# A change to a kernel

A Trainium2 kernel in raw Bass. Each change is traced through the code before it is run; then its result is given, and at the end why.

## The inputs

From the reference program:

~~~python
kernel_name = 'mk_gps_d1_gnn_r32_342e00'
~~~

The reference program's inputs, by name, type and shape:

~~~text
x: float32 [3125, 256]
src: int32 [53125]
dst: int32 [53125]
edge_attr_128: float32 [53125, 128]
L0_gnn_u: float32 [64, 64]
L0_gnn_W1: float32 [384, 512]
L0_gnn_b1: float32 [512]
L0_gnn_W2: float32 [512, 128]
L0_gnn_b2: float32 [128]
L0_gnn_W3: float32 [448, 1024]
L0_gnn_b3: float32 [1024]
L0_gnn_W4: float32 [1024, 256]
L0_gnn_b4: float32 [256]
L0_gnn_gamma: float32 [256]
L0_gnn_beta: float32 [256]
L0_mix_Wqkv: float32 [768, 256]
L0_mix_bqkv: float32 [768]
L0_mix_Wproj: float32 [256, 256]
L0_mix_bproj: float32 [256]
L0_mix_temperature: float32 [1, 8, 1, 1]
L0_ffn_gate_w: float32 [256, 16]
L0_ffn_gate_b: float32 [16]
L0_ffn_w1: float32 [16, 256, 512]
L0_ffn_b1: float32 [16, 512]
L0_ffn_w2: float32 [16, 512, 256]
L0_ffn_b2: float32 [16, 256]
L0_ffn_gamma: float32 [256]
L0_ffn_beta: float32 [256]
~~~

## The kernel

This version passes the check below. Parts that the changes do not touch are left out, as marked.

~~~python
import concourse.bass as bass
from concourse import mybir
from contextlib import ExitStack
F32 = mybir.dt.float32
F32R = mybir.dt.float32r
BF16 = mybir.dt.bfloat16
I32 = mybir.dt.int32
U32 = mybir.dt.uint32
ALU = mybir.AluOpType
ACT = mybir.ActivationFunctionType
X = mybir.AxisListType.X
P = 128
N = 3125
D = 256
ED = 128
HID = 512
E = 53125
NT = (N + P - 1) // P
LAST = N - (NT - 1) * P
ET = E // P
EL = E - ET * P
G = 5
# ... lines 23 to 29 stand in the diff
NF = 16 * HD
FT = HD + HQ + 1
TW = 64
assert FT <= TW and 2 * TW == P
FB = NF // P
VW = HD + 1
FH = 4 * D
NE = 16
FE = 512
MT = (2 * N + NE * (P - 1)) // P
DEEP = 4
SET = 2
CAP = N + P
assert MT % DEEP == 0 and NE % SET == 0
SCALE = float(HD) ** 0.25
# ... lines 45 to 50 left out
    return bass.AP(tensor=ap.tensor, offset=ap.offset + start, ap=[[0, n], [1, width]])
class Chain:
    def __init__(self, eng, sem, turn, per):
        self.eng, self.sem, self.start, self.per, self.n = eng, sem, turn * per, per, 0
    def __call__(self, ins):
        self.n += 1
        assert self.n <= self.per
        ins.then_inc(self.sem, 1)
        self.eng.wait_ge(self.sem, self.start + self.n)
    def end(self):
        assert self.n == self.per, (self.n, self.per)
def each_tile(eng, body):
    body(0, 0, 0, P, P)
    body(1, 0, 1, P, P)
    half = NT // 2
# ... lines 66 to 71 left out
def known(t, least):
    return not isinstance(t, int) or t >= least
def known_before(t, end):
    return not isinstance(t, int) or t < end
def tile_rows(t):
    return LAST if isinstance(t, int) and t == NT - 1 else P
def carry_wait(eng, carrier):
    eng.sem_inc(carrier, 1)
class Memory:
    def __init__(self, nc, tag):
        self.nc, self.tag, self.ctx, self.sems = nc, tag, ExitStack(), []
# ... lines 83 to 87 left out
    def sb(self, name, shape, dt=F32):
        return self.ctx.enter_context(self.nc.sbuf_tensor(self.tag + name, shape, dt))
    def ps(self, name, shape):
        return self.ctx.enter_context(self.nc.psum_tensor(self.tag + name, shape, F32))
    def sem(self, name):
        self.sems.append(self.ctx.enter_context(self.nc.semaphore(self.tag + name)))
        return self.sems[-1]
    def clear_sems(self):
        with self.nc.Block() as block:
            @block.sync
            def _(sp):
                for sem in self.sems:
                    sp.sem_clear(sem)
def setup_phase(nc, m, c, a):
    with Memory(nc, "s_") as l:
# ... lines 103 to 106 left out
        dst_i = l.sb("dst_i", [P, ET + 1], I32)
# ... lines 108 to 118 left out
        lohi_made = l.sem("lohi_made")
        spread = l.sem("spread")
        with nc.Block() as block:
            @block.sync
            def _(sp):
                sp.dma_start(groups_i[0:NG, :], a["dst"][0:NG * G * P].rearrange("(g e) -> g e", g=NG)).then_inc(dst_in, 16)
                sp.dma_start(groups_i[NG:NG + 1, :], a["dst"][E - G * P:E].rearrange("(g e) -> g e", g=1)).then_inc(dst_in, 16)
                sp.dma_start(dst_i[:, 0:ET], a["dst_cols"]).then_inc(dst_in, 16)
                sp.dma_start(dst_i[0:EL, ET:ET + 1], a["dst_tail"]).then_inc(dst_in, 16)
                sp.dma_start(c["src"][:, 0:ET], a["src_cols"]).then_inc(src_in, 16)
                sp.dma_start(c["src"][0:EL, ET:ET + 1], a["src_tail"]).then_inc(src_in, 16)
                sp.dma_start(c["w1b"][:, :], a["W1"][D:D + ED, :]).then_inc(src_in, 16)
                sp.wait_ge(src_in, 48)
            @block.gpsimd
            def _(pool):
                nc.gpsimd.memset(c["ident"][:, :], 0.0).then_inc(filled, 1)
                nc.gpsimd.memset(c["ones"][:, :], 1.0).then_inc(filled, 1)
# ... lines 136 to 138 left out
                nc.gpsimd.affine_select(out=c["ident"][:, :], in_=c["ident"][:, :], compare_op=ALU.not_equal,
                                        fill=1.0, base=0, pattern=[[-1, P]], channel_multiplier=1).then_inc(ident_made, 1)
                nc.gpsimd.tensor_copy(c["ones_bf16"][:, :], c["ones"][:, :])
                nc.gpsimd.affine_select(out=c["before"][:, :], in_=c["before"][:, :], compare_op=ALU.is_gt,
                                        fill=0.0, base=0, pattern=[[1, P]], channel_multiplier=-1).then_inc(masks_made, 1)
                nc.gpsimd.iota(c["iota"][:, :], pattern=[[1, W]], base=0, channel_multiplier=0,
# ... lines 145 to 149 left out
            def _(dve):
                n = [0]
                def link(ins):
                    n[0] += 1
                    ins.then_inc(step, 1)
                    dve.wait_ge(step, n[0])
                link(nc.vector.memset(c["eps"][:, :], LN_EPS))
                link(nc.vector.memset(c["sums"][:, :, :, :], 0.0))
                link(nc.vector.memset(c["tail_sums"][:, :, :], 0.0))
                link(nc.vector.memset(lo_rows[:, :], 1.0))
                dve.wait_ge(dst_in, 64)
                link(nc.vector.tensor_reduce(lohi[:, 0:1], groups_i[:, :], X, ALU.min))
# ... lines 162 to 170 stand in the diff
                link(nc.vector.tensor_reduce(widest[:, :], span[0:1, :], X, ALU.max))
                link(nc.vector.tensor_copy(windows_i[:, :], widest[:, :]))
# ... lines 173 to 182 stand in the diff
                pe.wait_ge(lohi_made, 1)
                nc.tensor.matmul(ps_lo[:, 0:NG + 1], lo_rows[:, :], c["ident"][0:NG + 1, 0:NG + 1], start=True, stop=True).then_inc(spread, 1)
                nc.tensor.matmul(ps_hi[:, 0:NG + 1], hi_rows[:, :], c["ident"][0:NG + 1, 0:NG + 1], start=True, stop=True).then_inc(spread, 1)
        l.clear_sems()
def node_phase(nc, m, c, a, d):
    with Memory(nc, "a_") as l:
        w1a = l.sb("w1a", [P, 2, HID])
        wkv = l.sb("wkv", [P, 2, 2 * D])
        b1_all = l.sb("b1_all", [P, HID])
# ... lines 192 to 195 left out
        proj = [l.sb(f"proj{p}", [P, HID]) for p in range(2)]
# ... lines 197 to 207 left out
        ps_kv = [l.ps(f"ps_sum{j}", [P, 512]) for j in range(3)]
        tail_place = [(0, 3 * FB * VW), (1, 3 * FB * VW), (2, 2 * FB * VW), (2, 2 * FB * VW + VN)]
        assert 3 * FB * VW + VN <= 512 and 2 * FB * VW + 2 * VN <= 512
        ps_t = l.ps("ps_t", [P, 2, 2, P])
        ps_p = [l.ps(f"ps_p{p}", [P, 512]) for p in range(2)]
        ps_k = [l.ps(f"ps_k{p}", [P, 512]) for p in range(2)]
# ... lines 214 to 237 left out
        with nc.Block() as block:
            @block.gpsimd
            def _(pool):
                for k in range(FB + 1):
                    nc.gpsimd.memset(c["acc"][:, k, :], 0.0).then_inc(acc_cleared, 1)
                pool.wait_ge(acc_cleared, FB + 1)
            @block.sync
            def _(sp):
# ... lines 246 to 249 left out
                sp.dma_start(b1_all[:, :], rows(a["b1"], P, HID)).then_inc(weights_in, 16)
                sp.dma_start(bkv_all[:, :], rows(a["bqkv"], P, 2 * D, D)).then_inc(weights_in, 16)
                def body(t, i, p, r, nr):
                    sp.wait_ge(xn_ready, t + 1)
                    ahead = t + 2 if not isinstance(t, int) or t + 2 < NT else None
                    if ahead is not None:
                        n = LAST if isinstance(t, int) and t == NT - 3 else P
                        sp.dma_start(x_in[p][0:n, :], x_d[bass.ds(ahead * P, n), :]).then_inc(x_loaded[p], 16)
                    sp.dma_start(d["xn"][bass.ds(t * P, r), :], xn[p][0:r, :]).then_inc(xn_stored[p], 16)
                    sp.wait_ge(xT_ready, t + 1)
                    sp.dma_start(d["xT"][bass.ds(t * P, P), :].rearrange("k (c n) -> k c n", c=2)[:, :, 0:r],
                                 xT[p][:, :, 0:r]).then_inc(xT_stored[p], 16)
                    sp.wait_ge(p_ready, t + 1)
                    sp.dma_start(d["proj"][bass.ds(t * P, r), :], proj[p][0:r, :]).then_inc(p_stored[p], 16)
# ... lines 264 to 268 left out
            def _(dve):
# ... lines 270 to 278 left out
                def node_norm(t, i, p, r):
# ... lines 280 to 289 left out
                    nc.vector.tensor_scalar(xn[p][0:r, :], x_in[p][0:r, :], mv[0:r, 0:1], rstd[0:r, :],
                                            ALU.subtract, ALU.mult).then_inc(xn_ready, 1)
                    dve.wait_ge(xn_ready, t + 1)
                    link.end()
                def keys(t, i, p, r):
# ... lines 295 to 298 left out
                    nc.vector.tensor_tensor(proj[p][0:r, :], ps_p[p][0:r, :], b1_all[0:r, :], ALU.add).then_inc(p_ready, 1)
# ... lines 300 to 303 left out
                    nc.vector.tensor_reduce(ssq[0:r, :], k_sq[0:r, :, :], X, ALU.add).then_inc(ssq_ready, 1)
# ... lines 305 to 323 left out
                def body(t, i, p, r, nr):
                    keys(t, i, p, r)
                    if known_before(t, NT - 2):
                        node_norm(t + 2, i + 1, p, tile_rows(t + 2))
                each_tile(dve, body)
            @block.scalar
            def _(act):
                def root(t, i, p, r):
                    act.wait_ge(var_ready, t + 1)
                    nc.scalar.activation(rstd[0:r, :], mv[0:r, 1:2], ACT.Sqrt, bias=c["eps"][0:r, :]).then_inc(std_ready, 1)
# ... lines 334 to 342 left out
                def body(t, i, p, r, nr):
                    if nr:
                        copy_xT(t + 1, i + p, 1 - p, nr)
                    act.wait_ge(ssq_ready, t + 1)
                    nc.scalar.activation(norm[0:r, :], ssq[0:r, :], ACT.Sqrt, scale=SCALE * SCALE).then_inc(norm_ready, 1)
                    if known_before(t, NT - 2):
                        root(t + 2, i + 1, p, tile_rows(t + 2))
# ... lines 350 to 362 left out
            def _(pe):
# ... lines 364 to 370 left out
                        last = nc.tensor.transpose(ps_t[:, p, k, 0:r], xn[p][0:r, k * P:(k + 1) * P], c["ident"][0:r, 0:r])
                    last.then_inc(turned, 1)
                def sums(t, i, p, r):
                    pe.wait_ge(feat_ready, t + 1)
                    for h in range(H):
                        for b in range(FB):
                            at = ((h % 3) * FB + b) * VW
                            nc.tensor.matmul(ps_kv[h // 3][:, at:at + VN], feat[p][0:r, h, b * P:(b + 1) * P], v1[p][0:r, h, ZN:ZN + VN],
                                             start=False, stop=False, skip_group_check=True)
                    for m, (j, at) in enumerate(tail_place):
                        last = nc.tensor.matmul(ps_kv[j][:, at:at + VN], tail[p][0:r, 2 * m:2 * m + 2, :].rearrange("n h e -> n (h e)"),
# ... lines 382 to 384 left out
                def body(t, i, p, r, nr):
                    if isinstance(t, int) and t == 0:
# ... lines 387 to 397 left out
                    if nr:
                        turn(t + 1, i + p, 1 - p, nr)
                    if known(t, 1):
                        sums(t - 1, None, 1 - p, P)
                each_tile(pe, body)
                sums(NT - 1, NT // 2, 0, LAST)
        l.clear_sems()
def products(nc, kk, feat, r):
    one = kk[0:r, :, :]
    step = [list(x) for x in one.ap]
    shifted = bass.AP(tensor=one.tensor, offset=one.offset, ap=[step[0], step[1], [1, NF // HD], [1, HD]])
    return nc.vector.tensor_tensor(feat[0:r, :, 0:NF].rearrange("n h (d i) -> n h d i", i=HD),
                                   kk[0:r, :, 0:HD].unsqueeze(2).to_broadcast([r, H, NF // HD, HD]), shifted, ALU.mult)
# ... lines 411 to 433 stand in the diff
        with nc.If(passes > 1):
            with nc.Fori(1, passes):
                with nc.Block() as block:
                    @block.gpsimd
                    def _(pool):
                        pool.dma_reset()
                        for s in rows_in:
                            pool.sem_clear(s)
                    @block.sync
                    def _(sp):
                        for s in list(sems.values()) + attr_in:
# ... lines 445 to 452 stand in the diff
                        dve.wait_ge(c["base_moved"], 2)
# ... lines 454 to 622 stand in the diff
            "w2": l.sb("w2", [P, FB, ED]),
            "w3": l.sb("w3", [P, 3, FH]),
            "w3u": l.sb("w3u", [64, FH]),
            "u_col": l.sb("u_col", [64, 1]),
            "w4": l.sb("w4", [P, FH // P, D]),
            "wq": l.sb("wq", [P, 2, D]),
            "wproj": l.sb("wproj", [P, 2, D]),
            "gate_w": l.sb("gate_w", [P, 2, VN]),
# ... lines 631 to 642 left out
    def load(self, nc, sp, a):
# ... lines 644 to 663 left out
        with nc.allow_non_contiguous_dma(reason="a few bias columns"):
            for to, frm in pairs:
                sp.dma_start(to, frm).then_inc(self["in"], 16)
        self["loads"] = len(pairs)
def update_phase(nc, m, c, a, d, w):
    with Memory(nc, "u_") as l:
# ... lines 670 to 701 left out
        before, ones = c["before_bf16"], c["ones_bf16"]
# ... lines 703 to 709 left out
        ps_h = [l.ps(f"ps_h{j}", [P, 4, P]) for j in range(2)]
        ps_o = l.ps("ps_o", [P, 512])
        ps_s = l.ps("ps_s", [P, 512])
# ... lines 713 to 729 left out
        with nc.Block() as block:
            @block.sync
            def _(sp):
                def load(t, p, r):
                    sp.dma_start(x_in[p][0:r, :], a["x"][bass.ds(t * P, r), :]).then_inc(loaded[p], 16)
                    sp.dma_start(xn[p][0:r, :], d["xn"][bass.ds(t * P, r), :]).then_inc(loaded[p], 16)
                def load_xT(t, p, r):
                    sp.dma_start(xT[p][:, :, 0:r], d["xT"][bass.ds(t * P, P), :].rearrange("k (c n) -> k c n", c=2)[:, :, 0:r]).then_inc(xT_in[p], 16)
# ... lines 738 to 742 left out
                def body(t, i, p, r, nr):
                    ahead = None if isinstance(t, int) and t + 2 >= NT else LAST if isinstance(t, int) and t == NT - 3 else P
                    if ahead:
                        sp.wait_ge(s["mlp1_done"], 2 * t + 2)
                        load_xT(t + 2, p, ahead)
                    sp.wait_ge(s["z_ready"], t + 1)
                    sp.dma_start(d["z"][bass.ds(t * P, r), :], z[p][0:r, :]).then_inc(stored[p], 16)
                    sp.wait_ge(s["xr_ready"], t + 1)
                    sp.dma_start(d["xr"][bass.ds(t * P, r), :], xr[p][0:r, :]).then_inc(stored[p], 16)
                    if ahead:
                        load(t + 2, p, ahead)
# ... lines 754 to 757 left out
            def _(pe):
# ... lines 759 to 773 left out
                        last = nc.tensor.transpose(ps_turn[:, k, 0:r], z[p][0:r, k * P:(k + 1) * P], c["ident"][0:r, 0:r])
# ... lines 775 to 789 left out
                        last = nc.tensor.transpose(ps_f[(p + b) % 2][:, j, 0:r], frm, c["ident"][0:r, 0:r])
# ... lines 791 to 804 left out
                        last = nc.tensor.matmul(ps_agg[:, 0:r], w2[:, k, :], c["acc"][:, k, bass.ds(t * P, r)], start=(k == 0), stop=(k == FB - 1))
                    last.then_inc(s["agg_done"], 1)
                def count(t):
                    pe.wait_ge(s["routed"], t + 1)
                    nc.tensor.matmul(ps_pos[:, 0:NE], before[:, :], both[:, :], start=True, stop=True)
                    nc.tensor.matmul(ps_pos[:, NE:2 * NE], ones[:, :], both[:, :], start=True, stop=True).then_inc(s["counted"], 1)
# ... lines 811 to 851 left out
                        last = nc.tensor.transpose(ps_turn[:, k, 0:r], o[0:r, k * P:(k + 1) * P], c["ident"][0:r, 0:r])
# ... lines 853 to 869 left out
            def _(act):
                def root(t, i, p, r):
                    act.wait_ge(s["ssq_ready"], t + 1)
                    nc.scalar.activation(norm[0:r, :], ssq[0:r, :], ACT.Sqrt, scale=SCALE * SCALE).then_inc(s["norm_ready"], 1)
# ... lines 874 to 915 left out
            def _(dve):
# ... lines 917 to 982 left out
                def mean(t, i, p, r):
                    link = Chain(dve, s["agg_step"], t, 3)
                    counts = c["acc"][:, FB, bass.ds(t * P, r)]
# ... lines 986 to 1046 left out
            def _(pool):
                nc.gpsimd.iota(c["fill"][:, :], pattern=[[CAP, NE]], base=0, channel_multiplier=0,
                               allow_small_or_imprecise_dtypes=True).then_inc(s["fill_made"], 1)
                def body(t, i, p, r, nr):
                    pool.wait_ge(s["row_ready"], t + 1)
                    pool.wait_ge(s["z_ready"], t + 1)
                    carry_wait(pool, c["carrier_pool"])
                    for k in range(2):
                        nc.gpsimd.indirect_dma_start(
                            out=d["rows"][:, :], out_offset=bass.IndirectOffsetOnAxis(ap=row[p][0:r, k:k + 1].bitcast(U32), axis=0),
                            in_=z[p][0:r, :], in_offset=None).then_inc(placed[p], 16)
# ... lines 1058 to 1060 left out
def route_phase(nc, m, c, a, d, w):
    with Memory(nc, "r_") as l:
# ... lines 1063 to 1096 left out
        with nc.Block() as block:
            @block.sync
            def _(sp):
                load_set(sp, a, w, 0)
            @block.tensor
            def _(pe):
                pe.wait_ge(both_ready, 1)
                flat = both[:, :, :].rearrange("n t e -> n (t e)")
                nc.tensor.matmul(ps_rank[:, 0:NT * NE], c["before"][:, :], flat, start=True, stop=True).then_inc(ranked, 1)
                nc.tensor.matmul(ps_total[:, 0:NT * NE], c["ones"][:, :], flat, start=True, stop=True).then_inc(ranked, 1)
            @block.scalar
            def _(act):
# ... lines 1109 to 1111 left out
            def _(dve):
                n = [0]
                def link(ins):
                    n[0] += 1
                    ins.then_inc(step, 1)
                    dve.wait_ge(step, n[0])
# ... lines 1118 to 1157 left out
                link(nc.vector.tensor_scalar(first_row[:, :], c["iota"][0:1, 0:NE], float(CAP), None, ALU.mult))
# ... lines 1159 to 1173 left out
            def _(pool):
# ... lines 1175 to 1190 left out
def expert_phase(nc, m, c, a, d, w):
    with Memory(nc, "m_") as l:
# ... lines 1193 to 1198 left out
        ps_h = [l.ps(f"ps_h{p}", [P, FE // P, P]) for p in range(2)] * 2
# ... lines 1200 to 1220 left out
        with nc.Block() as block:
            @block.sync
            def _(sp):
# ... lines 1224 to 1233 left out
            def _(pe):
# ... lines 1235 to 1239 left out
                        last = nc.tensor.transpose(ps_t[p][:, k, :], z[p][:, k * P:(k + 1) * P], c["ident"][:, :])
                    last.then_inc(turned, 1)
                def up(t, i, p):
# ... lines 1243 to 1259 left out
                def body(t, i, p):
                    up(t, i, p)
                    if known_before(t, MT - 1):
                        turn(t + 1, i + (p + 1) // DEEP, (p + 1) % DEEP)
                    if known(t, 1):
                        down(t - 1, (p - 1) % DEEP)
# ... lines 1266 to 1268 left out
            def _(act):
                def load(t, p):
                    start = act.value_load(c["start"][0:1, bass.ds(t, 1)], min_val=0, max_val=NE * CAP - P)
                    act.dma_start(z[p][:, :], d["rows"][bass.ds(start, P), :]).then_inc(z_in[p], 16)
                for p in range(DEEP):
                    load(p, p)
                def body(t, i, p):
                    e = act.value_load(c["owner"][0:1, bass.ds(t, 1)], min_val=0, max_val=NE - 1)
                    act.wait_ge(up_done, t + 1)
                    if known(t, 2):
                        act.wait_ge(down_done, t - 1)
                    for f in range(FE // P):
                        last = nc.scalar.activation(hT[p][:, f, :], ps_h[p][:, f, :], ACT.Relu, bias=b1[:, bass.ds(e, 1), f])
                    last.then_inc(hT_ready, 1)
                    if not isinstance(i, int) or i + 1 < MT // DEEP:
                        load(t + DEEP, p)
                each(act, body)
            @block.vector
            def _(dve):
# ... lines 1288 to 1292 left out
                def place(t, p):
# ... lines 1294 to 1297 left out
                    nc.vector.tensor_copy(w1_tile[p][:, :, :].unsqueeze(1), w1[:, bass.ds(e, 1), :, :]).then_inc(w1_placed, 1)
# ... lines 1299 to 1305 left out
                def body(t, i, p):
                    if known_before(t, MT - 1):
                        place(t + 1, (p + 1) % DEEP)
                        copy_zT(t + 1, (p + 1) % DEEP)
                    if known(t, 1):
                        take(t - 1, (p - 1) % DEEP, i if p else i - 1)
# ... lines 1312 to 1314 left out
            def _(pool):
                def body(t, i, p):
                    pool.wait_ge(y_ready, t + 1)
                    pool.dma_start(d["outs"][bass.ds(t * P, P), :], y[p][:, :]).then_inc(y_out[p], 16)
# ... lines 1319 to 1321 left out
def combine_phase(nc, m, c, a, d, out):
    with Memory(nc, "c_") as l:
# ... lines 1324 to 1329 left out
        idx = [l.sb(f"idx{q}", [P, 2, 2], I32) for q in range(2)]
# ... lines 1331 to 1361 left out
        def each_pair(eng, body):
            body(0, 0, 0, PAIR, P)
            body(1, 0, 1, PAIR, P)
            with eng.Fori(1, NJ // 2) as i:
                body(2 * i, i, 0, PAIR, P)
                body(2 * i + 1, i, 1, PAIR, P)
            body(NJ - 1, NJ // 2, 0, [0], LAST)
        with nc.Block() as block:
            @block.sync
            def _(sp):
                def load(j, q, tiles, r):
                    for s in tiles:
                        sp.dma_start(xr[2 * q + s][0:r, :], d["xr"][bass.ds((2 * j + s) * P, r), :]).then_inc(loaded[q], 16)
# ... lines 1375 to 1378 left out
                def body(j, i, q, tiles, r):
                    sp.wait_ge(res_ready, j + 1)
                    for s in tiles:
                        sp.dma_start(out[bass.ds((2 * j + s) * P, r), :], res[2 * q + s][0:r, :]).then_inc(stored[q], 16)
                    if isinstance(j, int) and j == NJ - 3:
                        load(j + 2, q, [0], LAST)
                    elif known_before(j, NJ - 2):
                        load(j + 2, q, PAIR, P)
# ... lines 1387 to 1397 left out
            def _(pool):
                def body(j, i, q, tiles, r):
# ... lines 1400 to 1404 left out
                    nc.gpsimd.tensor_copy(idx[q][0:r, :, 0:n], c["slots"][0:r, :, bass.ds(2 * j, n)]).then_inc(picked, 1)
                    pool.wait_ge(picked, j + 1)
                    carry_wait(pool, c["carrier_pool"])
                    for s in tiles:
                        for k, to in enumerate((y1[2 * q + s], y2[2 * q + s])):
                            nc.gpsimd.indirect_dma_start(
                                out=to[0:r, :], out_offset=None, in_=d["outs"][:, :],
                                in_offset=bass.IndirectOffsetOnAxis(ap=idx[q][0:r, k, s:s + 1].bitcast(U32), axis=0)).then_inc(got[q], 16)
                each_pair(pool, body)
            @block.tensor
            def _(pe):
# ... lines 1416 to 1421 left out
                        last = nc.tensor.transpose(ps_t[q][:, s, 0:r], share[q][0:r, s, :], c["ident"][0:r, 0:r])
# ... lines 1423 to 1427 left out
                        nc.tensor.matmul(ps_b[q][0:r, s, :], c["ident"][0:r, 0:r], c["z_all"][0:r, bass.ds(2 * j + s, 1), :].rearrange("n t e -> n (t e)"),
                                         start=True, stop=False)
# ... lines 1430 to 1433 left out
            def _(act):
                def turn_share(j, q):
                    if known(j, 2):
                        act.wait_ge(bias_done, j - 1)
                    nc.scalar.activation(share[q][:, :, :], c["share"][:, bass.ds(2 * j, 2), :], ACT.Copy).then_inc(share_picked, 1)
# ... lines 1439 to 1441 left out
                def body(j, i, q, tiles, r):
                    n = len(tiles)
                    if known_before(j, NJ - 1):
                        turn_share(j + 1, 1 - q)
                    act.wait_ge(var_ready, j + 1)
                    nc.scalar.activation(rstd[q][0:r, 0:n], mv[0:r, 0:n, 1], ACT.Sqrt, bias=c["eps"][0:r, :]).then_inc(std_ready, 1)
                    act.wait_ge(scale_ready, j + 1)
                    for s in tiles:
                        b = 2 * q + s
                        last = nc.scalar.activation(y[b][0:r, :], y[b][0:r, :], ACT.Identity, bias=shift[q][0:r, s:s + 1], scale=rstd[q][0:r, s:s + 1])
                    last.then_inc(normed, 1)
                each_pair(act, body)
            @block.vector
            def _(dve):
# ... lines 1456 to 1501 left out
def gps_layer_kernel(nc, a, out):
    with Memory(nc, "k_") as m:
        c = {
            "ident": m.sb("ident", [P, P]),
            "ones": m.sb("ones", [P, P]),
            "before": m.sb("before", [P, P]),
            "iota": m.sb("iota", [P, W]),
            "eps": m.sb("eps", [P, 1]),
            "base": m.sb("base", [P, NG + 1]),
            "base_i": m.sb("base_i", [1, NG + 1], I32),
            "passes": m.sb("passes", [1, 1], I32),
# ... lines 1513 to 1515 left out
            "slots": m.sb("slots", [P, 2, NT], I32),
            "fill": m.sb("fill", [P, NE]),
            "owner": m.sb("owner", [1, MT], I32),
            "start": m.sb("start", [1, MT], I32),
# ... lines 1520 to 1524 left out
        d = {
            "xn": nc.dram_tensor("xn_kept", [N, D], F32, kind="Internal").ap(),
            "xT": nc.dram_tensor("xT_kept", [NT * P, 2 * P], F32, kind="Internal").ap(),
            "proj": nc.dram_tensor("proj_kept", [N, HID], F32, kind="Internal").ap(),
            "xr": nc.dram_tensor("xr_kept", [N, D], F32, kind="Internal").ap(),
            "z": nc.dram_tensor("z_kept", [N, D], F32, kind="Internal").ap(),
            "rows": nc.dram_tensor("rows_kept", [NE * CAP, D], F32, kind="Internal").ap(),
            "outs": nc.dram_tensor("outs_kept", [MT * P, D], F32, kind="Internal").ap(),
        }
        with Memory(nc, "n_") as n:
            c |= {
                "w1b": n.sb("w1b", [P, HID]),
                "ones_bf16": n.sb("ones_bf16", [P, P], BF16),
# ... lines 1538 to 1544 stand in the diff
            }
            setup_phase(nc, m, c, a)
            node_phase(nc, m, c, a, d)
            with Memory(nc, "v_") as v:
                w = UpdateWeights(v)
                edge_phase(nc, m, c, a, d, w)
                update_phase(nc, m, c, a, d, w)
        with Memory(nc, "o_") as o:
# ... lines 1553 to 1564 left out
def _layout(inputs):
# ... lines 1566 to 1568 left out
    src, dst = arr("src"), arr("dst")
    whole = ET * P
    return {
        "x": arr("x"),
        "dst": dst,
        "dst_cols": dst[:whole].reshape(ET, P).T,
        "dst_tail": dst[whole:].reshape(EL, 1),
        "src_cols": src[:whole].reshape(ET, P).T,
# ... lines 1577 to 1606 left out
~~~

## The check

Each version is built for the chip and then run in the instruction-level simulator with its race detector on. The run must end, and the outputs must be finite and agree with the reference within bounds. A version can fail by a data race, a semaphore race, a deadlock, NaN or inf, wrong values, a read of memory that it has not written, or a refusal by the build. The simulator fills memory that was never written with NaN and refuses most reads of bytes that still belong to an earlier tile.

## Change 1, to the kernel above

~~~diff
--- before.py
+++ after.py
@@ -23,7 +23,7 @@
 NG = ET // G
 assert NG * G == ET and NG % 2 == 1 and NT % 2 == 1
 W = 64
-LAG = 4
+LAG = 2
 H = 8
 HD = D // H
 HQ = HD // 2
@@ -162,9 +162,9 @@
                 link(nc.vector.tensor_reduce(lohi[:, 1:2], groups_i[:, :], X, ALU.max))
                 link(nc.vector.tensor_scalar(hi_rows[:, :], lo_rows[:, :], lohi[:, 1:2], None, ALU.mult))
                 link(nc.vector.tensor_scalar(lo_rows[:, :], lo_rows[:, :], lohi[:, 0:1], None, ALU.mult))
-                nc.vector.tensor_copy(c["to_base"][:, 0:ET], dst_i[:, 0:ET]).then_inc(lohi_made, 1)
+                nc.vector.tensor_copy(c["past_base"][:, 0:ET], dst_i[:, 0:ET]).then_inc(lohi_made, 1)
                 dve.wait_ge(lohi_made, 1)
-                link(nc.vector.tensor_copy(c["to_base"][0:EL, ET:ET + 1], dst_i[0:EL, ET:ET + 1]))
+                link(nc.vector.tensor_copy(c["past_base"][0:EL, ET:ET + 1], dst_i[0:EL, ET:ET + 1]))
                 dve.wait_ge(spread, 2)
                 link(nc.vector.tensor_copy(c["base"][:, :], ps_lo[:, 0:NG + 1]))
                 link(nc.vector.tensor_tensor(span[:, :], ps_hi[:, 0:NG + 1], c["base"][:, :], ALU.subtract))
@@ -173,10 +173,10 @@
                 link(nc.vector.tensor_scalar(windows_i[:, :], windows_i[:, :], W.bit_length() - 1, None, ALU.arith_shift_right))
                 link(nc.vector.tensor_scalar(c["passes"][:, :], windows_i[:, :], 1, None, ALU.add))
                 link(nc.vector.tensor_copy(c["base_i"][:, :], c["base"][0:1, :]))
-                view = c["to_base"][:, 0:ET].rearrange("p (g u) -> p g u", u=G)
-                link(nc.vector.tensor_tensor(view, c["base"][:, 0:NG].unsqueeze(2).to_broadcast([P, NG, G]), view, ALU.subtract))
-                link(nc.vector.tensor_tensor(c["to_base"][0:EL, ET:ET + 1], c["base"][0:EL, NG:NG + 1],
-                                             c["to_base"][0:EL, ET:ET + 1], ALU.subtract))
+                view = c["past_base"][:, 0:ET].rearrange("p (g u) -> p g u", u=G)
+                link(nc.vector.tensor_tensor(view, view, c["base"][:, 0:NG].unsqueeze(2).to_broadcast([P, NG, G]), ALU.subtract))
+                link(nc.vector.tensor_tensor(c["past_base"][0:EL, ET:ET + 1], c["past_base"][0:EL, ET:ET + 1],
+                                             c["base"][0:EL, NG:NG + 1], ALU.subtract))
             @block.tensor
             def _(pe):
                 pe.wait_ge(ident_made, 1)
@@ -411,23 +411,20 @@
 def edge_phase(nc, m, c, a, d, w):
     with Memory(nc, "e_") as l:
         w1b, ones = c["w1b"], c["ones_bf16"]
-        attr = [l.sb(f"attr{p}", [P, G * P]) for p in range(2)]
-        idx = [l.sb(f"idx{p}", [P, G], I32) for p in range(2)]
-        hid = [l.sb(f"hid{s}", [P, HID]) for s in range(2 * G)]
-        high = [l.sb(f"high{u}", [P, HID], F32R) for u in range(G)]
-        low = [l.sb(f"low{u}", [P, HID], F32R) for u in range(G)]
-        away = l.sb("away", [P, G, W])
-        hot = [l.sb(f"hot{p}", [P, G, W], F32R) for p in range(2)]
-        hot_sum = [l.sb(f"hot_sum{p}", [P, W], BF16) for p in range(2)]
-        window = [l.sb(f"window{p}", [W, HID]) for p in range(2)]
-        ps_h = [l.ps(f"ps_h{b}", [P, 512]) for b in range(4)]
-        ps_w = [l.ps(f"ps_w{p}", [W, 512]) for p in range(2)]
-        ps_s = [l.ps(f"ps_s{p}", [P, FB + 1, W]) for p in range(2)]
-        sems = {k: l.sem(k) for k in ("idx_ready", "prod_done", "added", "high_ready", "low_ready", "seg_done", "away_ready", "hot_ready",
-                                      "hot_summed", "window_ready", "sum_done", "acc_done")}
+        attr = [l.sb(f"attr{p}", [P, 2 * G * P]) for p in range(2)]
+        idx = [l.sb(f"idx{p}", [P, 2 * G], I32) for p in range(2)]
+        hid = [l.sb(f"hid{s}", [P, 2, HID]) for s in range(2 * G)]
+        hot = [l.sb(f"hot{p}", [P, 2 * G, W]) for p in range(2)]
+        hot_sum = [l.sb(f"hot_sum{p}", [P, 2, W], BF16) for p in range(2)]
+        window = [l.sb(f"window{p}", [P, HID]) for p in range(2)]
+        ps_h = [l.ps(f"ps_h{b}", [P, 2, 512]) for b in range(2)]
+        ps_w = [l.ps(f"ps_w{p}", [P, 512]) for p in range(2)]
+        ps_s = l.ps("ps_s", [P, 2 * FB, 2, W])
+        sems = {k: l.sem(k) for k in ("idx_ready", "prod_done", "added", "relu_ready", "seg_done", "hot_ready",
+                                      "hot_summed", "window_ready", "sum_done", "half_done", "tail_cleared", "acc_done")}
         attr_in = [l.sem(f"attr_in{p}") for p in range(2)]
         rows_in = [l.sem(f"rows_in{s}") for s in range(2 * G)]
-        everything = (nc, c, a, d, w1b, attr, idx, hid, high, low, away, hot, hot_sum, window, ones, ps_h, ps_w, ps_s,
+        everything = (nc, c, a, d, w1b, attr, idx, hid, hot, hot_sum, window, ones, ps_h, ps_w, ps_s,
                       sems, attr_in, rows_in)
         passes = nc.values_load(c["passes"][0:1, 0:1], min_val=1, max_val=(N + W - 1) // W + 1)
         edge_pass(True, w, *everything)
@@ -445,8 +442,8 @@
                             sp.sem_clear(s)
                     @block.vector
                     def _(dve):
-                        nc.vector.tensor_scalar(c["to_base"][:, 0:ET], c["to_base"][:, 0:ET], float(W), None, ALU.add)
-                        nc.vector.tensor_scalar(c["to_base"][0:EL, ET:ET + 1], c["to_base"][0:EL, ET:ET + 1], float(W), None, ALU.add)
+                        nc.vector.tensor_scalar(c["past_base"][:, 0:ET], c["past_base"][:, 0:ET], -float(W), None, ALU.add)
+                        nc.vector.tensor_scalar(c["past_base"][0:EL, ET:ET + 1], c["past_base"][0:EL, ET:ET + 1], -float(W), None, ALU.add)
                         nc.vector.tensor_scalar(c["base"][0:1, :], c["base"][0:1, :], float(W), float(N), ALU.add, ALU.min).then_inc(c["base_moved"], 1)
                         dve.wait_ge(c["base_moved"], 1)
                         nc.vector.tensor_copy(c["base_i"][:, :], c["base"][0:1, :]).then_inc(c["base_moved"], 1)
@@ -454,169 +451,183 @@
                         dve.sem_clear(c["base_moved"])
                 edge_pass(False, w, *everything)
         nc.end_ifs()
-def edge_pass(first, weights, nc, c, a, d, w1b, attr, idx, hid, high, low, away, hot, hot_sum, window, ones, ps_h, ps_w, ps_s,
+def edge_pass(first, weights, nc, c, a, d, w1b, attr, idx, hid, hot, hot_sum, window, ones, ps_h, ps_w, ps_s,
               sems, attr_in, rows_in):
-    idx_ready, prod_done, added, high_ready = sems["idx_ready"], sems["prod_done"], sems["added"], sems["high_ready"]
-    low_ready, seg_done, hot_ready, hot_summed = sems["low_ready"], sems["seg_done"], sems["hot_ready"], sems["hot_summed"]
-    away_ready = sems["away_ready"]
+    idx_ready, prod_done, added, relu_ready = sems["idx_ready"], sems["prod_done"], sems["added"], sems["relu_ready"]
+    seg_done, hot_ready, hot_summed = sems["seg_done"], sems["hot_ready"], sems["hot_summed"]
     window_ready, sum_done, acc_done = sems["window_ready"], sems["sum_done"], sems["acc_done"]
-    def each_group(eng, body):
-        body(0, 0, 0, G, P)
-        body(1, 0, 1, G, P)
-        with eng.Fori(1, NG // 2) as i:
-            body(2 * i, i, 0, G, P)
-            body(2 * i + 1, i, 1, G, P)
-        body(NG - 1, NG // 2, 0, G, P)
-        body(NG, NG // 2, 1, 1, EL)
-    banks = [0, 1, 2, 3, 0, 1, 2, 3, 1, 2]
-    assert len(banks) == 2 * G
-    back = [next(k for k in range(1, 2 * G + 1) if banks[s - k] == banks[s]) for s in range(2 * G)]
+    NP = (NG + 1) // 2
+    BOTH = [(0, P), (1, P)]
+    ENDS = [[(0, P), (1, EL)]] + [[(0, P)]] * (G - 1)
+    FULL = [BOTH] * G
+    assert NP % 2 == 0
+    def each_pair(eng, body):
+        body(0, 0, 0, FULL)
+        body(1, 0, 1, FULL)
+        with eng.Fori(1, NP // 2 - 1) as i:
+            body(2 * i, i, 0, FULL)
+            body(2 * i + 1, i, 1, FULL)
+        body(NP - 2, NP // 2 - 1, 0, FULL)
+        body(NP - 1, NP // 2 - 1, 1, ENDS)
+    def steps_of(q):
+        return ENDS if isinstance(q, int) and q == NP - 1 else FULL
     with nc.Block() as block:
         @block.sync
         def _(sp):
-            def body(g, i, p, n, r):
-                if known(g, 2):
-                    sp.wait_ge(prod_done, G * (g - 1))
-                sp.dma_start(attr[p][:, 0:(n - 1) * P + r], a["attrT"][:, bass.ds(g * (G * P), (n - 1) * P + r)]).then_inc(attr_in[p], 16)
-            body(0, 0, 0, G, P)
-            body(1, 0, 1, G, P)
-            if first:
-                weights.load(nc, sp, a)
-            with sp.Fori(1, NG // 2) as i:
-                body(2 * i, i, 0, G, P)
-                body(2 * i + 1, i, 1, G, P)
-            body(NG - 1, NG // 2, 0, G, P)
-            body(NG, NG // 2, 1, 1, EL)
+            def body(q, i, p, steps):
+                if known(q, 2):
+                    sp.wait_ge(prod_done, G * (q - 1))
+                n = 2 * G * P if steps is FULL else G * P + EL
+                sp.dma_start(attr[p][:, 0:n], a["attrT"][:, bass.ds(q * (2 * G * P), n)]).then_inc(attr_in[p], 16)
+                if first and isinstance(q, int) and q == 1:
+                    weights.load(nc, sp, a)
+            each_pair(sp, body)
         @block.gpsimd
         def _(pool):
-            def body(g, i, p, n, r):
-                if known(g, 2):
+            def body(q, i, p, steps):
+                n = 2 * G if steps is FULL else G + 1
+                if known(q, 2):
                     for u in range(G):
-                        pool.wait_ge(rows_in[p * G + u], 16 * i)
-                nc.gpsimd.tensor_copy(idx[p][0:r, 0:n], c["src"][0:r, bass.ds(g * G, n)]).then_inc(idx_ready, 1)
-                pool.wait_ge(idx_ready, g + 1)
-                for u in range(n):
-                    if known(g, 2):
-                        pool.wait_ge(low_ready, (g - 2) * G + u + 1)
+                        pool.wait_ge(rows_in[p * G + u], 32 * i)
+                if steps is FULL:
+                    nc.gpsimd.tensor_copy(idx[p][:, 0:n], c["src"][:, bass.ds(q * 2 * G, n)]).then_inc(idx_ready, 1)
+                    pool.wait_ge(idx_ready, q + 1)
+                else:
+                    nc.gpsimd.tensor_copy(idx[p][:, 0:G], c["src"][:, ET - G:ET]).then_inc(idx_ready, 1)
+                    nc.gpsimd.tensor_copy(idx[p][0:EL, G:G + 1], c["src"][0:EL, ET:ET + 1]).then_inc(idx_ready, 1)
+                    pool.wait_ge(idx_ready, NP + 1)
+                for u, halves in enumerate(steps):
+                    if known(q, 2):
+                        pool.wait_ge(seg_done, (q - 2) * G + u + 1)
                     carry_wait(pool, c["carrier_pool"])
-                    nc.gpsimd.indirect_dma_start(
-                        out=hid[p * G + u][0:r, :], out_offset=None, in_=d["proj"][:, :],
-                        in_offset=bass.IndirectOffsetOnAxis(ap=idx[p][0:r, u:u + 1].bitcast(U32), axis=0)).then_inc(rows_in[p * G + u], 16)
-            each_group(pool, body)
+                    for half, r in halves:
+                        nc.gpsimd.indirect_dma_start(
+                            out=hid[p * G + u][0:r, half, :], out_offset=None, in_=d["proj"][:, :],
+                            in_offset=bass.IndirectOffsetOnAxis(ap=idx[p][0:r, half * G + u:half * G + u + 1].bitcast(U32), axis=0)).then_inc(rows_in[p * G + u], 16)
+            each_pair(pool, body)
         @block.tensor
         def _(pe):
-            def segment(g, p, u, n, r):
-                pe.wait_ge(low_ready, g * G + u + 1)
+            def product(q, i, p, u, halves):
                 if u == 0:
-                    pe.wait_ge(hot_ready, g + 1)
-                    if known(g, 2):
-                        pe.wait_ge(window_ready, g - 1)
-                nc.tensor.matmul(ps_w[p][:, :], hot[p][0:r, u, :], high[u][0:r, :], start=(u == 0), stop=False)
-                nc.tensor.matmul(ps_w[p][:, :], hot[p][0:r, u, :], low[u][0:r, :], start=False, stop=(u == n - 1)).then_inc(seg_done, 1)
-            def turn_window(g, p, r):
-                pe.wait_ge(window_ready, g + 1)
-                pe.wait_ge(hot_summed, g + 1)
-                if known(g, 2):
-                    pe.wait_ge(acc_done, g - 1)
+                    pe.wait_ge(attr_in[p], 16 * (i + 1))
+                if known(q * G + u, 2):
+                    pe.wait_ge(added, q * G + u - 1)
+                for half, r in halves:
+                    at = (half * G + u) * P
+                    last = nc.tensor.matmul(ps_h[(p + u) % 2][0:r, half, :], attr[p][:, at:at + r], w1b[:, :], start=True, stop=True)
+                last.then_inc(prod_done, 1)
+            def segment(q, p, u, steps):
+                pe.wait_ge(relu_ready, q * G + u + 1)
+                if u == 0:
+                    pe.wait_ge(hot_ready, q + 1)
+                    if known(q, 2):
+                        pe.wait_ge(window_ready, q - 1)
+                for half, r in steps[u]:
+                    n = sum(half in [h for h, _ in halves] for halves in steps)
+                    last = nc.tensor.matmul(ps_w[p][half * W:(half + 1) * W, :], hot[p][0:r, half * G + u, :], hid[p * G + u][0:r, half, :],
+                                            start=(u == 0), stop=(u == n - 1))
+                last.then_inc(seg_done, 1)
+            def turn_window(q, p):
+                pe.wait_ge(window_ready, q + 1)
+                pe.wait_ge(hot_summed, q + 1)
+                if known(q, 1):
+                    pe.wait_ge(acc_done, q)
                     carry_wait(pe, c["carrier_pe"])
                 for k in range(FB):
-                    nc.tensor.transpose(ps_s[p][:, k, :], window[p][:, k * P:(k + 1) * P], c["ident"][0:W, 0:W])
-                nc.tensor.matmul(ps_s[p][:, FB, :], ones[0:r, :], hot_sum[p][0:r, :], start=True, stop=True).then_inc(sum_done, 1)
-            def body(g, i, p, n, r):
-                for u in range(n):
-                    if u == 0:
-                        pe.wait_ge(attr_in[p], 16 * (i + 1))
-                    s = p * G + u
-                    if known(g * G + u, back[s]):
-                        pe.wait_ge(added, g * G + u - back[s] + 1)
-                    nc.tensor.matmul(ps_h[banks[s]][0:r, :], attr[p][:, u * P:u * P + r], w1b[:, :], start=True, stop=True).then_inc(prod_done, 1)
+                    nc.tensor.transpose(ps_s[:, k, :, :], window[p][:, k * P:(k + 1) * P], c["ident"][:, :])
+                nc.tensor.matmul(ps_s[:, FB, :, :], ones[:, :], hot_sum[p][:, :, :], start=True, stop=True).then_inc(sum_done, 1)
+            def body(q, i, p, steps):
+                for u in range(G):
+                    product(q, i, p, u, steps[u])
                     if u >= LAG:
-                        segment(g, p, u - LAG, n, r)
-                    elif known(g, 1):
-                        segment(g - 1, 1 - p, u + G - LAG, G, P)
-                    if u == G - 1 and known(g, 1):
-                        turn_window(g - 1, 1 - p, P)
-            each_group(pe, body)
-            for u in range(G - LAG + 1, G):
-                segment(NG - 1, 0, u, G, P)
-            segment(NG, 1, 0, 1, EL)
-            turn_window(NG - 1, 0, P)
-            turn_window(NG, 1, EL)
+                        segment(q, p, u - LAG, steps)
+                    elif known(q, 1):
+                        segment(q - 1, 1 - p, u + G - LAG, FULL)
+                    if u == LAG + 1 and known(q, 1):
+                        turn_window(q - 1, 1 - p)
+            each_pair(pe, body)
+            for u in range(G - LAG, G):
+                segment(NP - 1, 1, u, ENDS)
+            turn_window(NP - 1, 1)
         @block.vector
         def _(dve):
-            def add_window(g, p):
-                at = dve.value_load(c["base_i"][0:1, bass.ds(g, 1)], min_val=0, max_val=N)
-                dve.wait_ge(sum_done, g + 1)
-                if known(g, 1):
-                    dve.wait_ge(acc_done, g)
-                nodes = c["acc"][:, :, bass.ds(at, W)]
-                nc.vector.tensor_tensor(nodes, ps_s[p][:, :, :], nodes, ALU.add).then_inc(acc_done, 1)
-            def split(g, p, u, r):
-                dve.wait_ge(high_ready, g * G + u + 1)
-                nc.vector.scalar_tensor_tensor(low[u][0:r, :], hid[p * G + u][0:r, :], 0.0, high[u][0:r, :],
-                                               ALU.max, ALU.subtract).then_inc(low_ready, 1)
-            def body(g, i, p, n, r):
-                for u in range(n):
+            def add_windows(q):
+                dve.wait_ge(sum_done, q + 1)
+                for half in range(2):
+                    at = dve.value_load(c["base_i"][0:1, bass.ds(2 * q + half, 1)], min_val=0, max_val=N)
+                    if half == 0 and known(q, 1):
+                        dve.wait_ge(acc_done, q)
+                    if half == 1:
+                        dve.wait_ge(half_done, q + 1)
+                    nodes = c["acc"][:, :, bass.ds(at, W)]
+                    ins = nc.vector.tensor_tensor(nodes, ps_s[:, 0:FB + 1, half, :], nodes, ALU.add)
+                    ins.then_inc(half_done if half == 0 else acc_done, 1)
+            half_done, tail_cleared = sems["half_done"], sems["tail_cleared"]
+            def one_hot(q, p, steps):
+                if known(q, 2):
+                    dve.wait_ge(seg_done, G * (q - 1))
+                if steps is FULL:
+                    nc.vector.tensor_tensor(hot[p][:, :, :], c["iota"][:, :].unsqueeze(1).to_broadcast([P, 2 * G, W]),
+                                            c["past_base"][:, bass.ds(q * 2 * G, 2 * G)].unsqueeze(2).to_broadcast([P, 2 * G, W]), ALU.is_equal).then_inc(hot_ready, 1)
+                else:
+                    nc.vector.memset(hot[p][:, G, :], 0.0).then_inc(tail_cleared, 1)
+                    nc.vector.tensor_tensor(hot[p][:, 0:G, :], c["iota"][:, :].unsqueeze(1).to_broadcast([P, G, W]),
+                                            c["past_base"][:, ET - G:ET].unsqueeze(2).to_broadcast([P, G, W]), ALU.is_equal)
+                    dve.wait_ge(tail_cleared, 1)
+                    nc.vector.tensor_tensor(hot[p][0:EL, G, :], c["iota"][0:EL, :],
+                                            c["past_base"][0:EL, ET:ET + 1].to_broadcast([EL, W]), ALU.is_equal).then_inc(hot_ready, 1)
+            def count(q, p, steps):
+                dve.wait_ge(hot_ready, q + 1)
+                if known(q, 2):
+                    dve.wait_ge(sum_done, q - 1)
+                with nc.allow_low_precision("counts up to G are exact"):
+                    if steps is FULL:
+                        nc.vector.tensor_reduce(hot_sum[p][:, :, :], hot[p][:, :, :].rearrange("e (s u) w -> e s w u", s=2), X, ALU.add).then_inc(hot_summed, 1)
+                    else:
+                        nc.vector.tensor_copy(hot_sum[p][:, 1, :], hot[p][:, G, :])
+                        nc.vector.tensor_reduce(hot_sum[p][:, 0, :], hot[p][:, 0:G, :].rearrange("e u w -> e w u"), X, ALU.add).then_inc(hot_summed, 1)
+            one_hot(0, 0, FULL)
+            def body(q, i, p, steps):
+                for u in range(G):
                     s = p * G + u
-                    dve.wait_ge(prod_done, g * G + u + 1)
-                    dve.wait_ge(rows_in[s], 16 * (i + 1))
-                    nc.vector.tensor_tensor(hid[s][0:r, :], ps_h[banks[s]][0:r, :], hid[s][0:r, :], ALU.add).then_inc(added, 1)
-                    if u >= 1:
-                        split(g, p, u - 1, r)
-                    elif known(g, 1):
-                        split(g - 1, 1 - p, G - 1, P)
-                    if u == min(2, n - 1):
-                        dve.wait_ge(hot_ready, g + 1)
-                        if known(g, 2):
-                            dve.wait_ge(sum_done, g - 1)
-                        with nc.allow_low_precision("counts up to G are exact"):
-                            nc.vector.tensor_reduce(hot_sum[p][0:r, :], hot[p][0:r, 0:n, :].rearrange("e u w -> e w u"), X, ALU.add).then_inc(hot_summed, 1)
-                    if u == 0 and known(g, 2):
-                        add_window(g - 2, p)
-            each_group(dve, body)
-            split(NG, 1, 0, EL)
-            add_window(NG - 1, 0)
-            add_window(NG, 1)
-            dve.wait_ge(acc_done, NG + 1)
+                    dve.wait_ge(prod_done, q * G + u + 1)
+                    dve.wait_ge(rows_in[s], 32 * i + 16 * len(steps[u]) if steps is not FULL else 32 * (i + 1))
+                    if steps[u] is BOTH:
+                        last = nc.vector.tensor_tensor(hid[s][:, :, :], ps_h[(p + u) % 2][:, :, :], hid[s][:, :, :], ALU.add)
+                    else:
+                        for half, r in steps[u]:
+                            last = nc.vector.tensor_tensor(hid[s][0:r, half, :], ps_h[(p + u) % 2][0:r, half, :], hid[s][0:r, half, :], ALU.add)
+                    last.then_inc(added, 1)
+                    if u == 0 and known(q, 2):
+                        add_windows(q - 2)
+                    if u == 1:
+                        count(q, p, steps)
+                    if u == G - 1 and known_before(q, NP - 1):
+                        one_hot(q + 1, 1 - p, steps_of(q + 1))
+            each_pair(dve, body)
+            add_windows(NP - 2)
+            add_windows(NP - 1)
+            dve.wait_ge(acc_done, NP)
         @block.scalar
         def _(act):
-            def copy_window(g, p, n):
-                act.wait_ge(seg_done, g * G + n)
-                if known(g, 2):
-                    act.wait_ge(sum_done, g - 1)
+            def copy_window(q, p):
+                act.wait_ge(seg_done, (q + 1) * G)
+                if known(q, 2):
+                    act.wait_ge(sum_done, q - 1)
                 nc.scalar.activation(window[p][:, :], ps_w[p][:, :], ACT.Copy).then_inc(window_ready, 1)
-            def one_hot(g, p, n, r):
-                act.wait_ge(away_ready, g + 1)
-                if known(g, 2):
-                    act.wait_ge(seg_done, G * (g - 1))
-                nc.scalar.activation(hot[p][0:r, 0:n, :], away[0:r, 0:n, :], ACT.Relu, scale=-1.0, bias=c["ones"][0:r, 0:1]).then_inc(hot_ready, 1)
-            def square(g, u, n, r):
-                if known(g, 1) and u == 0:
-                    act.wait_ge(hot_ready, g)
-                ins = nc.scalar.activation(away[0:r, u:u + 1, :], c["iota"][0:r, :].unsqueeze(1), ACT.Square,
-                                           bias=c["to_base"][0:r, bass.ds(g * G + u, 1)])
-                if u == n - 1:
-                    ins.then_inc(away_ready, 1)
-            for u in range(G):
-                square(0, u, G, P)
-            one_hot(0, 0, G, P)
-            def body(g, i, p, n, r):
-                for u in range(n):
-                    act.wait_ge(added, g * G + u + 1)
-                    if known(g, 1):
-                        act.wait_ge(seg_done, (g - 1) * G + u + 1)
-                    nc.scalar.activation(high[u][0:r, :], hid[p * G + u][0:r, :], ACT.Relu).then_inc(high_ready, 1)
-                    if known_before(g, NG):
-                        nn, nr = (1, EL) if isinstance(g, int) and g == NG - 1 else (G, P)
-                        if u < nn:
-                            square(g + 1, u, nn, nr)
-                        if u == n - 1:
-                            one_hot(g + 1, 1 - p, nn, nr)
-                    if u == 2 and known(g, 1):
-                        copy_window(g - 1, 1 - p, G)
-            each_group(act, body)
-            copy_window(NG - 1, 0, G)
-            copy_window(NG, 1, 1)
+            def body(q, i, p, steps):
+                for u in range(G):
+                    act.wait_ge(added, q * G + u + 1)
+                    if steps[u] is BOTH:
+                        last = nc.scalar.activation(hid[p * G + u][:, :, :], hid[p * G + u][:, :, :], ACT.Relu)
+                    else:
+                        for half, r in steps[u]:
+                            last = nc.scalar.activation(hid[p * G + u][0:r, half, :], hid[p * G + u][0:r, half, :], ACT.Relu)
+                    last.then_inc(relu_ready, 1)
+                    if u == LAG and known(q, 1):
+                        copy_window(q - 1, 1 - p)
+            each_pair(act, body)
+            copy_window(NP - 1, 1)
 class UpdateWeights(dict):
     def __init__(self, l):
         self.update({
@@ -1538,7 +1549,7 @@
                 "before_bf16": n.sb("before_bf16", [P, P], BF16),
                 "zeros": n.sb("zeros", [P, 512]),
                 "src": n.sb("src", [P, ET + 1], I32),
-                "to_base": n.sb("to_base", [P, ET + 1]),
+                "past_base": n.sb("past_base", [P, ET + 1]),
                 "sums": n.sb("sums", [P, FB, H, VN]),
                 "tail_sums": n.sb("tail_sums", [P, H // 2, VN]),
                 "acc": n.sb("acc", [P, FB + 1, N + W]),
~~~

### Trace

1. Hunks in order.
   - `LAG` goes from 4 to 2.
   - Setup: `to_base` becomes `past_base`, and the subtraction is reversed to dst − base.
   - Edge buffers work on pairs of groups: `attr` [P,1280], `hid` [P,2,512], `hot` F32 [P,10,64], `hot_sum` [P,2,64], `window` [P,512], `ps_h` 2×[P,2,512], `ps_w` 2×[P,512], one `ps_s` [P,8,2,64]. `high`, `low` and `away` go. `relu_ready`, `half_done` and `tail_cleared` arrive.
   - Between passes, `past_base` gets −W.
   - `edge_pass`: all five engine streams are rewritten.
   - The dictionary entry is renamed.

2. Constants. E=53125, so ET=415, EL=5, NG=83, NP=42. With H=8 and D=256, HD=32, NF=512, FB=4. `each_pair` runs q=0, 1, then i=1..19 (q=2..39), then 40 with i=20 and 41 with i=20 and `ENDS`. All 42 pairs are covered, parity matching p. `attr` at q=41 starts at 52480 and takes 645 columns, ending at 53125. `base_i` index 2q+half ends at 83, inside its 84 columns.

3. Setup sign. `view - base` gives dst − base; base later grows by W, and `past_base` gets `-float(W)`. The test is `iota == past_base`, so the sign agrees. The tail column is written only in rows 0:EL and read only there, so no NaN is read.

4. PSUM space. `ps_h` takes 2×4096 bytes, `ps_w` 2×2048, `ps_s` 8·2·64·4=4096: 16384 bytes, exactly eight banks. In `ps_s`, k=0..3 fill the first bank and k=4 (FB) starts the second. Each transpose and the count matmul stays in one bank. The DVE read `ps_s[:, 0:FB + 1, half, :]` spans two; the Trainium skill says one instruction may read several PSUM banks.

5. SBUF. `hid` now takes 40960 bytes, what `hid`+`high`+`low` took. `attr` adds 5120, hot net of `away` 1280, `hot_sum` 256. The total cannot be formed because weight and constant lines are left out; growth is about 6.6 KiB.

6. Do two accumulation groups in one `ps_w` bank destroy each other? Half 0 writes partitions 0–63, half 1 64–127, each with `start=(u == 0)`. The Trainium skill's PSUM page states that the clear covers the bank × the quadrants written, and that groups in different quadrants are independent. Columns start at partition 0 or 64 with 64 outputs, a legal column position. Operands are plain F32 on both sides. In `ENDS`, half 1 has n=1, so u=0 both starts and stops with K=5; rows 64–127 are still written before the window copy.

7. Gather. `rows_in[s]` gets 32 per visit. Reuse of `idx` waits for `32 * i`; DVE waits for `32 * (i + 1)`. At q=41, i=20: 640+16·2=672 for u=0 and 656 for the others. Two DMAs share the semaphore, but each wait demands the full sum of both, so no partial count passes. `idx_ready`: 41 earlier plus two gives 43 = NP+1. `hid` overwrite waits `seg_done` ≥ (q−2)·5+u+1, after that slot's matmuls, which themselves follow `relu_ready` and `added`.

8. Product. Index n=5q+u uses `ps_h[(p + u) % 2]`, which alternates since G is odd. It waits `added` ≥ n−1, so add n−2 has read that pair. n=0,1 need none; n=2 waits for 1. `attr` overwrite waits `prod_done` ≥ 5(q−1), all products of pair q−2.

9. ReLU is in place on `hid` after `added`, and `segment` waits `relu_ready` ≥ 5q+u+1. Removed `seg_done` waits for `high[u]` go with those buffers. With LAG=2, products u=0,1 run segments 3,4 of the previous pair and u=2..4 run 0..2; the tail loop does 3 and 4 of pair 41. `seg_done` ends at 210 = 42·5, which `copy_window(41)` awaits.

10. Can the window chain deadlock? At pair q, u=2, ACT copies window q−1 after `seg_done` ≥ 5q, met at PE's u=1. PE's `turn_window(q-1)` at u=3 needs `window_ready` q, `hot_summed` q (count at u=1 of q−1) and `acc_done` ≥ q−1. DVE's `add_windows(q-2)` at u=0 of q supplies that, needing `sum_done` q−1 from PE at u=3 of q−1. At q=2: `turn_window(1)` needs `acc_done` 1 from `add_windows(0)`. At the end, `turn_window(41)` needs 41 from `add_windows(40)`, which needs `sum_done` 41 from pair 41, u=3. Then `add_windows(41)` brings 42. No cycle.

11. Single `ps_s`: refill waits `acc_done` ≥ q, raised by half 1 of `add_windows(q-1)`; half 1 of `add_windows(q)` waits `half_done` ≥ q+1. Both halves of q−1 are therefore read first, and DVE reads wait `sum_done`. Overlapping `acc` windows are serialised by the same two waits.

12. `hot`: `one_hot(q)` runs in pair q−1, u=4, waiting `seg_done` ≥ 5(q−1). Is `count(q-2)` finished reading? The `prod_done` wait just before implies a later `added` increment, which DVE raised after that count. The tail clears column G, waits `tail_cleared`, then writes 5 rows; `tail_cleared` and `half_done` sit in `sems`, cleared between passes. `count` awaits `hot_ready`, and `hot_sum` reuse awaits `sum_done` ≥ q−1. The unsignalled tail copy precedes a reduce on DVE's FIFO queue that carries the increment.

13. `window[p]` reuse waits `sum_done` ≥ q−1, and `ps_w[p]` restart waits `window_ready` ≥ q−1. Both hold at q=2, where the values are 1.

14. New operand: `transpose(ps_s[:, k, :, :], window[...], ident)` has a three-dimensional output [128,2,64] against 128 columns. The bytes are contiguous and 128 elements match; the Trainium skill does not say how a builder compares shapes. The count reduce into BF16 is inside `allow_low_precision`, and counts up to 5 are exact.

15. Weighing. No wait is missing and no count disagrees. The riskiest new access is the single `ps_s`, closed by `pe.wait_ge(acc_done, q)`; the three-dimensional transpose output remains the main uncertainty. The forecast is a pass.

Verdict before the run: it passes the check (chance of passing: 80 in 100).

### Result

The version passed the check. It also gave the right result on a Trainium2 chip.

## Why change 1 passed

A near version deadlocked:

~~~text
DeadlockException: Deadlock detected!
simulate(): machine quiescent with 14 timeline(s) still parked — deadlock:
  Core 0: DVE waits for an instruction of its own.
  The program has branches, so an instruction said to be still to come may never run.
  Core 0: DVE is stuck at I-2087 (TensorTensor, kernel.py:577): e_half_done (Sem149) is 41 and must be >= 42. DVE I-2103 (TensorTensor, kernel.py:563) would add 1, but comes 8 instructions after this wait, on the same engine; 10 more instructions would add to it.
[cut]
~~~

From that version to this one:

~~~diff
--- before.py
+++ after.py
@@ -422,5 +422,5 @@
         ps_s = l.ps("ps_s", [P, 2 * FB, 2, W])
         sems = {k: l.sem(k) for k in ("idx_ready", "prod_done", "added", "relu_ready", "seg_done", "hot_ready",
-                                      "hot_summed", "window_ready", "sum_done", "half_done", "acc_done")}
+                                      "hot_summed", "window_ready", "sum_done", "half_done", "tail_cleared", "acc_done")}
         attr_in = [l.sem(f"attr_in{p}") for p in range(2)]
         rows_in = [l.sem(f"rows_in{s}") for s in range(2 * G)]
@@ -563,5 +563,5 @@
                     ins = nc.vector.tensor_tensor(nodes, ps_s[:, 0:FB + 1, half, :], nodes, ALU.add)
                     ins.then_inc(half_done if half == 0 else acc_done, 1)
-            half_done = sems["half_done"]
+            half_done, tail_cleared = sems["half_done"], sems["tail_cleared"]
             def one_hot(q, p, steps):
                 if known(q, 2):
@@ -571,8 +571,8 @@
                                             c["past_base"][:, bass.ds(q * 2 * G, 2 * G)].unsqueeze(2).to_broadcast([P, 2 * G, W]), ALU.is_equal).then_inc(hot_ready, 1)
                 else:
-                    nc.vector.memset(hot[p][:, G, :], 0.0).then_inc(half_done, 1)
+                    nc.vector.memset(hot[p][:, G, :], 0.0).then_inc(tail_cleared, 1)
                     nc.vector.tensor_tensor(hot[p][:, 0:G, :], c["iota"][:, :].unsqueeze(1).to_broadcast([P, G, W]),
-                                            c["past_base"][:, ET - G:ET].unsqueeze(2).to_broadcast([P, G, W]), ALU.is_equal).then_inc(half_done, 1)
-                    dve.wait_ge(half_done, NP - 2 + 2)
+                                            c["past_base"][:, ET - G:ET].unsqueeze(2).to_broadcast([P, G, W]), ALU.is_equal)
+                    dve.wait_ge(tail_cleared, 1)
                     nc.vector.tensor_tensor(hot[p][0:EL, G, :], c["iota"][0:EL, :],
                                             c["past_base"][0:EL, ET:ET + 1].to_broadcast([EL, W]), ALU.is_equal).then_inc(hot_ready, 1)
~~~

It holds because the tail pair's clear has its own counter. In `one_hot` for pair 41, `hot[p][:, G, :]` is zeroed, and rows `0:EL` are rewritten only after `dve.wait_ge(tail_cleared, 1)`. The only increment of `tail_cleared` is on the memset earlier in the same stream, so the wait is always met. It sits in `sems`, whose clearing starts from `list(sems.values())`, so a second pass starts from zero.

The near version counted on `half_done`. `one_hot(41)` is issued in pair 40 at u=4, when DVE has issued `add_windows(0)` to `add_windows(38)`: 39 first halves. The memset and the wide compare add 2, giving 41. The wait asked `NP - 2 + 2` = 42. The next increment is the first half of `add_windows(39)`, in pair 41, behind the wait on the same engine. The message says this: "is 41 and must be >= 42", the next adder "8 instructions after this wait".

In this version only `add_windows` raises `half_done`, so `half_done >= q + 1` means half 0 of q has completed. With two extra increments, half 1 of pair 39 would find its 40 already reached (not run).

The rule, that a wait's count must come from increments issued ahead of it on a lone producer's stream, rests on the code and message.

The trace in hindsight. Step 12 decided it: it read the clear, the `tail_cleared` wait and the rewrite in order, and steps 10 and 11 traced the window chain. The growth in step 5, recounted from the printed shapes with `idx`, is 6,696 bytes, nearer 6.5 KiB than 6.6. The 84 base columns, the 672 and 656 waited for on `rows_in`, 210 for `seg_done` and 16384 PSUM bytes all recount.

Step 11 relied on `half_done >= q + 1` without counting its increments; the run of the near version shows that a count on this semaphore can go wrong. Step 12 also passed over the unsignalled compare of columns `0:G`, which now leaves its signal to the following compare.

Step 5's total rested on left-out lines, and step 14 left open the three-dimensional transpose output. The build and the run settle both, and the chip run gave the right result.

To carry over. When a one-off tail step waits on a semaphore that a loop also raises, count the increments issued before that wait at its place in the engine's stream, and check that its own increments do not satisfy the loop's later waits early.
